# A change to a kernel

A Trainium2 kernel in raw Bass. Each change is traced through the code before it is run; then its result is given, and at the end why.

## The inputs

The reference program's inputs, by name, type and shape:

~~~text
x: float32 [64, 128, 512]
adj: float32 [64, 128, 128]
L0_gnn_n2e_q_w: float32 [512, 512]
L0_gnn_n2e_q_b: float32 [512]
L0_gnn_n2e_k_w: float32 [512, 512]
L0_gnn_n2e_k_b: float32 [512]
L0_gnn_n2e_v_w: float32 [512, 512]
L0_gnn_n2e_v_b: float32 [512]
L0_gnn_e2n_q_w: float32 [512, 512]
L0_gnn_e2n_q_b: float32 [512]
L0_gnn_e2n_k_w: float32 [512, 512]
L0_gnn_e2n_k_b: float32 [512]
L0_gnn_e2n_v_w: float32 [512, 512]
L0_gnn_e2n_v_b: float32 [512]
L0_gnn_norm1_g: float32 [512]
L0_gnn_norm1_b: float32 [512]
L0_gnn_norm2_g: float32 [512]
L0_gnn_norm2_b: float32 [512]
L0_gnn_norm3_g: float32 [512]
L0_gnn_norm3_b: float32 [512]
L0_gnn_ffn_w1: float32 [2048, 512]
L0_gnn_ffn_b1: float32 [2048]
L0_gnn_ffn_w2: float32 [512, 2048]
L0_gnn_ffn_b2: float32 [512]
~~~

## The kernel

This version passes the check below. Parts that the changes do not touch are left out, as marked.

~~~python
from contextlib import ExitStack
import concourse.bass as bass
from concourse import mybir
P = 128
D = 512
C = D // P
B = 64
T = B * P
GB = 4
GT = GB * P
NG = B // GB
H = 8
HD = D // H
FF = 4 * D
FC = FF // P
SCALE = float(HD) ** -0.5
EPS = 1e-5
MASKED = -1e30
LARGEST = 3e38
F32 = mybir.dt.float32
F32R = mybir.dt.float32r
F16 = mybir.dt.float16
BF16 = mybir.dt.bfloat16
ALU = mybir.AluOpType
ACT = mybir.ActivationFunctionType
PROJ = GB + 2 * C
PROJ_BANKS = 4
def key_place(g, u):
    return PROJ * g + 2 + 3 * u - skipped(g, u)
def query_place(g, u):
    return PROJ * g + 3 + 3 * u - skipped(g, u)
def skipped(g, u):
    return 1 if isinstance(g, int) and g == 2 * NG - 1 and u == C - 1 else 0
def value_place(g, b):
    return PROJ * g + (b - 2) * 3 + 4 if b >= 2 else (PROJ * (g - 1) + 10 + 3 * b if not (isinstance(g, int) and g == 0) else b)
UNIT = GB * 2
NORM_TILES = {"dve_scratch": [P, 2 + GB], "moments": [P, GB, 2], "spread": [P, GB], "rstd": [P, GB]}
def wait(engine, semaphore, value):
    if isinstance(value, int) and value <= 0:
        return
    engine.wait_ge(semaphore, value)
def gate(engine, semaphore, value, scratch):
    if not isinstance(value, int):
        engine.wait_ge(semaphore, value)
        engine.memset(scratch, 0.0)
    else:
        engine.wait_ge(semaphore, value)
def pool_gate(engine, semaphore, value, scratch):
    engine.wait_ge(semaphore, value)
    if not isinstance(value, int):
        engine.tensor_tensor(scratch[:, 0:1], scratch[:, 1:2], scratch[:, 2:3], ALU.add)
def over_groups(engine, body, start=0):
    body(start, 0)
    body(start + 1, 1)
    with engine.Fori(start // 2 + 1, (start + NG) // 2 - 1) as i:
        body(2 * i, 0)
        body(2 * i + 1, 1)
    body(start + NG - 2, 0)
    body(start + NG - 1, 1)
def row(vector):
    return vector.rearrange("(a d) -> a d", a=1).to_broadcast([P, D])
class Shared:
    def __init__(self, nc, ctx):
        def sb(n, shape, dtype=F32):
            return ctx.enter_context(nc.sbuf_tensor(n, shape, dtype))
        def sem(n):
            return ctx.enter_context(nc.semaphore(n))
# ... lines 68 to 78 left out
        self.pool_scratch = sb("pool_scratch", [P, 4])
# ... lines 80 to 85 left out
        self.proj_bank, self.score_bank = (
            [ctx.enter_context(nc.psum_tensor(f"{n}{i}", [P, 512], F32)) for i in range(count)]
# ... lines 88 to 91 left out
class FeedForwardWeights:
    def __init__(self, nc, ctx, m, w1, w2, b1):
        with ExitStack() as reused:
            def sb(n, shape, dtype=F32R):
                return reused.enter_context(nc.sbuf_tensor(n, shape, dtype))
            def block_of(n):
                return sb(f"{n}_hi", [P, C, D]), sb(f"{n}_lo", [P, C, D])
# ... lines 99 to 104 left out
        first, second, third = ((m.weight_hi[w], m.weight_lo[w]) for w in "vkq")
# ... lines 106 to 115 left out
        self.arrived = [ctx.enter_context(nc.semaphore(f"ffn_weights_in{i}")) for i in range(2)]
        self.hi_ready, self.ready = (ctx.enter_context(nc.semaphore(f"ffn_weight_{n}")) for n in ("hi_ready", "ready"))
        self.bias_1_in = ctx.enter_context(nc.semaphore("ffn_bias_1_in"))
        self.bias_1, self.bias_1_view = m.feed_forward["bias_1"], b1
        self.nc = nc
    def load_bias(self, sp):
        sp.dma_start(self.bias_1[:], self.bias_1_view).then_inc(self.bias_1_in, 16)
    def load(self, sp, n):
        wait(sp, self.ready, n - 1)
        half = self.raw[:, 2 * (n % 2):2 * (n % 2) + 2, :]
        sp.dma_start(half, self.pieces[n][0]).then_inc(self.arrived[n % 2], 16)
    def high(self, act, n):
        act.wait_ge(self.arrived[n % 2], 16 * (n // 2 + 1))
        half = self.raw[:, 2 * (n % 2):2 * (n % 2) + 2, :]
        self.nc.scalar.copy(self.pieces[n][1], half).then_inc(self.hi_ready, 1)
    def low(self, dve, n):
        _, hi, lo = self.pieces[n]
        dve.wait_ge(self.hi_ready, n + 1)
        half = self.raw[:, 2 * (n % 2):2 * (n % 2) + 2, :]
        self.nc.vector.tensor_tensor(lo, half, hi.bitcast(F32), ALU.subtract).then_inc(self.ready, 1)
def attention_passes(nc, ctx, m, block, passes, feed_forward, nodes_features, residual, identity_in):
    last_group = 2 * NG
    def starts(group):
        return isinstance(group, int) and group == 0
    def ends(group):
        return isinstance(group, int) and group == last_group
    def opens(group):
        return isinstance(group, int) and group % NG == 0 and group < last_group
    def below(group, count):
        return isinstance(group, int) and group < count
    def at(group, value):
        return isinstance(group, int) and group == value
    def over_passes(engine, body):
        for n in range(2):
            def neighbours(group, parity):
                if isinstance(group, int):
                    body(group, parity, (group - 1) // NG, n, (group + 1) // NG)
                else:
                    body(group, parity, n, n, n)
            over_groups(engine, neighbours, n * NG)
        body(last_group, 0, 1, None, None)
    def sb(n, shape, dtype, where):
        return where.enter_context(nc.sbuf_tensor(f"att_{n}", shape, dtype))
    def sem(n):
        return ctx.enter_context(nc.semaphore(f"att_{n}"))
    def bank(n):
        return ctx.enter_context(nc.psum_tensor(f"att_{n}", [P, 512], F32))
    wh, wl, source_raw, source_hi, source_lo = m.weight_hi, m.weight_lo, m.source_raw, m.source_hi, m.source_lo
# ... lines 164 to 170 left out
    pool_scratch = m.pool_scratch
# ... lines 172 to 183 left out
        v_part = [[sb(f"v{i}_{p}", [P, GB, D], BF16, reused) for i in range(3)] for p in range(2)]
        v_rest = sb("v_rest", [P, 2, D], F32, reused)
# ... lines 186 to 196 left out
    constants_in, query_in, adj_in = sem("constants_in"), sem("query_in"), sem("adj_in")
    tokens_in = [sem(f"tokens_in{u}") for u in range(C)]
    source_in, bias_v_in = m.source_in, m.bias_row_in
    weight_hi, weight_lo = sem("weight_hi"), sem("weight_lo")
    zeroed, sp_steps = sem("zeroed"), sem("sp_steps")
    source_hi_ready, source_ready = m.source_hi_ready, m.source_ready
    query_hi_ready, query_ready = sem("query_hi_ready"), sem("query_ready")
    key_half_ready = sem("key_half_ready")
    projected, proj_hi_ready, proj_split = sem("projected"), sem("proj_hi_ready"), sem("proj_split")
    v_middle_ready, values_ready = sem("v_middle_ready"), sem("values_ready")
    mask_ready = sem("mask_ready")
    scored, masked, exped = sem("scored"), sem("masked"), sem("exped")
    p_hi_ready, p_lo_ready, hi_turned, lo_turned = sem("p_hi_ready"), sem("p_lo_ready"), sem("hi_turned"), sem("lo_turned")
    weighed, inverted = sem("weighed"), sem("inverted")
    biased, summed, stats_ready, moments_ready = sem("biased"), sem("summed"), sem("stats_ready"), sem("moments_ready")
    spread_ready, rstd_ready = sem("spread_ready"), sem("rstd_ready")
    centred = sem("centred")
    turned_ready, turned_copied = sem("turned_ready"), sem("turned_copied")
    turned_out = m.turned_out
# ... lines 216 to 220 left out
    out_tokens_view = passes[1]["out_tokens"].rearrange("(b p) d -> p b d", p=P)
    def key_bank(u):
        return proj_bank[(2 + 3 * u) % PROJ_BANKS]
    def query_bank(u):
        return proj_bank[(3 + 3 * u) % PROJ_BANKS]
    def value_bank(g, b):
        return proj_bank[(value_place(g, b) if starts(g) else value_place(1, b)) % PROJ_BANKS]
    def pass_of(group, own):
        return group // NG if isinstance(group, int) else own
    def pair(data, u):
        return data[:, :, u * P:(u + 1) * P]
    def weight_in(sp, n, w):
        sp.dma_start(weight_raw[w][:], passes[n]["w" + w].rearrange("(c p) n -> p c n", p=P)).then_inc(weights_in[w], 16)
    def value_bias_in(sp, n):
        sp.dma_start(bias_v[:], row(passes[n]["bv"])).then_inc(bias_v_in, 16)
    def load_source(sp, g, own):
        sp.wait_ge(source_ready, C * g)
        n = pass_of(g, own)
        if n >= 1:
            for s in turned_out:
                sp.wait_ge(s, 32 * (g - NG + 1))
        sp.dma_start(source_raw[:], source_view[n][:, :, bass.ds((g - n * NG) * GT, GT)]).then_inc(source_in, 16)
    def load_tokens(sp, g, own, u):
        wait(sp, summed, C * (g - 1) + u + 1)
        n = pass_of(g, own)
        sp.dma_start(pair(tokens, u), residual_view[:, bass.ds((g - n * NG) * GB, GB), u * P:(u + 1) * P]).then_inc(tokens_in[u], 16)
    def turn_probabilities(sp, n):
        wait(sp, weighed, n)
        sp.sem_inc(sp_steps, 1)
        sp.wait_ge(p_hi_ready, 2 * n + 2)
        sp.sem_inc(sp_steps, 1)
        sp.dma_start_transpose(pt_hi[:], p_hi[:].rearrange("p j i -> p (j i)")).then_inc(hi_turned, 16)
        sp.wait_ge(p_lo_ready, 2 * n + 2)
        sp.sem_inc(sp_steps, 1)
        sp.dma_start_transpose(pt_lo[:], p_lo[:].rearrange("p j i -> p (j i)")).then_inc(lo_turned, 16)
    def store_turned(sp, g, own, b):
        sp.wait_ge(turned_copied, GB * g + b + 1)
        n = pass_of(g, own)
        sp.dma_start(out_view[n][:, :, bass.ds((g - n * NG) * GT + b * P, P)], turned[:, b % 2]).then_inc(turned_out[b % 2], 16)
    def store_tokens(sp, g, parity):
        sp.wait_ge(centred, GB * g + GB)
        sp.sem_inc(sp_steps, 1)
        sp.dma_start(out_tokens_view[:, bass.ds((g - NG) * GB, GB), :], total[parity][:]).then_inc(tokens_out, 16)
# ... lines 264 to 329 left out
    def copy_turned(act, g, own, b):
        own = pass_of(g, own)
        act.wait_ge(turned_ready, GB * g + b + 1)
        wait(act, turned_out[b % 2], 16 * (2 * g + b // 2))
        for c in range(C):
            last = nc.scalar.activation(turned[:, b % 2, c, :], turn_bank[:, c * P:(c + 1) * P], ACT.Identity,
                                        bias=shift_column[own][:, c:c + 1], scale=gain_column[own][:, c:c + 1])
        last.then_inc(turned_copied, 1)
    @block.scalar
    def _(act):
        act.wait_ge(source_in, 16)
        for c in range(C):
            nc.scalar.copy(source_hi[0][:, c, :], source_raw[:, c, :]).then_inc(source_hi_ready, 1)
        def weights_high(n, w):
            act.wait_ge(weights_in[w], 16 * n + 16)
            for c in range(C):
                nc.scalar.copy(wh[w][:, c, :], weight_raw[w][:, c, :]).then_inc(weight_hi, 1)
        for w in "vkq":
            weights_high(0, w)
        act.wait_ge(constants_in, 9 * 16)
        act.wait_ge(zeroed, 6)
        def value_high(g, parity, b):
            n = value_place(g, b)
            act.wait_ge(projected, n + 1)
            nc.scalar.copy(v_part[parity][0][:, b, :], value_bank(g, b)[:]).then_inc(proj_hi_ready, 1)
        def key_high(g, own, u):
            act.wait_ge(projected, key_place(g, u) + 1)
            nc.scalar.activation(k_hi[0:HD, 0, :], key_bank(u)[0:HD, :], ACT.Identity,
                                 bias=bias_k[own][0:HD, u:u + 1]).then_inc(key_half_ready, 1)
            nc.scalar.activation(k_hi[HD:P, 1, :], key_bank(u)[HD:P, :], ACT.Identity,
                                 bias=bias_k[own][HD:P, u:u + 1]).then_inc(proj_hi_ready, 1)
        def query_high(g, own, u):
            act.wait_ge(projected, query_place(g, u) + 1)
            nc.scalar.activation(q_hi[:], query_bank(u)[:], ACT.Identity, bias=bias_q[own][:, u:u + 1]).then_inc(proj_hi_ready, 1)
        def exponentials(n, side, h):
            for j in range(4 * h, 4 * h + 4):
                act.wait_ge(masked, UNIT * n + j + 1)
                nc.scalar.activation(probs[:, j, :], probs[:, j, :], ACT.Exp, bias=minus_max[:, j:j + 1], scale=-1.0,
                                     accum_out=row_sum[:, side, j:j + 1]).then_inc(exped, 1)
        def probabilities_high(n, h):
            if h == 0:
                wait(act, hi_turned, 16 * n)
            act.wait_ge(exped, UNIT * n + 4 * h + 4)
            nc.scalar.copy(p_hi[:, 4 * h:4 * h + 4, :], probs[:, 4 * h:4 * h + 4, :]).then_inc(p_hi_ready, 1)
        def split_queries(g):
            act.wait_ge(query_in, 16 * (g - NG) + 16)
            if opens(g):
                act.wait_ge(weight_lo, 6 * C)
            for c in range(C):
                nc.scalar.copy(query_hi[:, c, :], query_raw[:, c, :]).then_inc(query_hi_ready, 1)
        def split_source(g, parity, chunks):
            if chunks[0] == 0:
                act.wait_ge(source_in, 16 * g + 32)
            for c in chunks:
                nc.scalar.copy(source_hi[1 - parity][:, c, :], source_raw[:, c, :]).then_inc(source_hi_ready, 1)
        def softmax(g, u, h):
            n = C * g + u
            exponentials(n, u % 2, h)
        def body(g, parity, before, own, after):
# ... lines 389 to 396 left out
            for u in range(C):
                n = C * g + u - 1
                first = starts(g) and u == 0
                if u == 2 and own != after:
                    act.wait_ge(projected, value_place(g, 3) + 1)
                    if after == 1:
                        weights_high(1, "v")
# ... lines 404 to 439 left out
    def inverse_spread(pool, g):
        pool_gate(pool, moments_ready, GB * g + GB, pool_scratch)
        nc.gpsimd.tensor_scalar(spread[:], moments[:, :, 1], EPS, None, ALU.add).then_inc(spread_ready, 1)
        pool.wait_ge(spread_ready, g + 1)
        nc.gpsimd.tensor_tensor(rstd[:], spread[:], half[:], ALU.pow).then_inc(rstd_ready, 1)
    @block.gpsimd
    def _(pool):
        nc.gpsimd.memset(half[:], -0.5).then_inc(zeroed, 1)
        nc.gpsimd.memset(pool_scratch[:], 0.0).then_inc(zeroed, 1)
        pool.wait_ge(zeroed, 6)
        def value_low(g, parity, b):
            pool_gate(pool, proj_split, value_place(g, b) + 1, pool_scratch)
            nc.gpsimd.tensor_copy(v_part[parity][1][:, b, :], v_rest[:, b % 2, :]).then_inc(v_middle_ready, 1)
            pool.wait_ge(v_middle_ready, GB * g + b + 1)
            nc.gpsimd.tensor_tensor(v_part[parity][2][:, b, :], v_rest[:, b % 2, :], v_part[parity][1][:, b, :],
                                    ALU.subtract).then_inc(values_ready, 1)
        def split_queries(g):
            for c in range(C):
                pool.wait_ge(query_hi_ready, C * (g - NG) + c + 1)
                nc.gpsimd.tensor_tensor(query_lo[:, c, :], query_raw[:, c, :], query_hi[:, c, :].bitcast(F32),
                                        ALU.subtract).then_inc(query_ready, 1)
        def split_source(g, parity, chunks):
            for c in chunks:
                pool.wait_ge(source_hi_ready, C * g + C + c + 1)
                nc.gpsimd.tensor_tensor(source_lo[1 - parity][:, c, :], source_raw[:, c, :],
                                        source_hi[1 - parity][:, c, :].bitcast(F32), ALU.subtract).then_inc(source_ready, 1)
        def add_bias(g, u):
            pool.wait_ge(tokens_in[u], 16 * g + 16)
            nc.gpsimd.tensor_tensor(pair(tokens, u), pair(tokens, u),
                                    bias_v[:, u * P:(u + 1) * P].rearrange("p (o d) -> p o d", o=1).to_broadcast([P, GB, P]),
                                    ALU.add).then_inc(biased, 1)
        value_low(0, 0, 0)
        pool.wait_ge(bias_v_in, 16)
        add_bias(0, 0)
        def body(g, parity, before, own, after):
            if ends(g):
                return
            value_low(g, parity, 1)
            split_source(g, parity, range(0, 2))
            add_bias(g, 1)
            value_low(g, parity, 2)
            split_source(g, parity, range(2, 4))
            add_bias(g, 2)
            value_low(g, parity, 3)
            if not starts(g):
                inverse_spread(pool, g - 1)
            if own == 1 and after == 1:
                split_queries(g + 1)
            add_bias(g, 3)
            if not at(g, last_group - 1):
                value_low(g + 1, 1 - parity, 0)
                if own != after:
                    pool.wait_ge(bias_v_in, 16 * after + 16)
                add_bias(g + 1, 0)
        over_passes(pool, body)
    def centre(dve, g, parity):
        dve.wait_ge(rstd_ready, g + 1)
        for b in range(GB):
            data = total[parity][:, b, :]
            nc.vector.tensor_scalar(data, data, moments[:, b, 0:1], rstd[:, b:b + 1], ALU.subtract, ALU.mult).then_inc(centred, 1)
    def add_weighed(dve, g, parity, own, u):
        n = C * g + u
        dve.wait_ge(exped, UNIT * (n + 1))
        nc.vector.reciprocal(row_inverse[:, u % 2, :], row_sum[:, u % 2, :]).then_inc(inverted, 1)
        dve.wait_ge(inverted, n + 1)
        dve.wait_ge(weighed, n + 1)
        dve.wait_ge(biased, n + 1)
        if u == 0:
            wait(dve, centred, GB * (g - 1))
            wait(dve, turned_ready, GB * (g - 1))
            if own == 1:
                wait(dve, tokens_out, 16 * (g - 1 - NG))
        for j in range(UNIT):
            b, column = j // 2, u * P + (j % 2) * HD
# ... lines 514 to 525 left out
    def _(dve):
# ... lines 527 to 530 left out
        def weights_low(n, w):
            for c in range(C):
                dve.wait_ge(weight_hi, C * (3 * n + "vkq".index(w)) + c + 1)
                nc.vector.tensor_tensor(wl[w][:, c, :], weight_raw[w][:, c, :], wh[w][:, c, :].bitcast(F32),
                                        ALU.subtract).then_inc(weight_lo, 1)
        for c in range(C):
            dve.wait_ge(source_hi_ready, c + 1)
            nc.vector.tensor_tensor(source_lo[0][:, c, :], source_raw[:, c, :], source_hi[0][:, c, :].bitcast(F32),
                                    ALU.subtract).then_inc(source_ready, 1)
        for w in "vkq":
            weights_low(0, w)
        dve.wait_ge(constants_in, 9 * 16)
        dve.wait_ge(zeroed, 6)
        def value_rest(g, parity, b):
            dve.wait_ge(proj_hi_ready, value_place(g, b) + 1)
            wait(dve, values_ready, GB * g + b - 1)
            nc.vector.tensor_tensor(v_rest[:, b % 2, :], value_bank(g, b)[:], v_part[parity][0][:, b, :],
                                    ALU.subtract).then_inc(proj_split, 1)
        def key_low(g, own, u):
            dve.wait_ge(key_half_ready, C * g + u + 1)
            nc.vector.scalar_tensor_tensor(k_lo[0:HD, 0, :], key_bank(u)[0:HD, :], bias_k[own][0:HD, u:u + 1],
                                           k_hi[0:HD, 0, :].bitcast(F32), ALU.add, ALU.subtract)
            dve.wait_ge(proj_hi_ready, key_place(g, u) + 1)
            nc.vector.scalar_tensor_tensor(k_lo[HD:P, 1, :], key_bank(u)[HD:P, :], bias_k[own][HD:P, u:u + 1],
                                           k_hi[HD:P, 1, :].bitcast(F32), ALU.add, ALU.subtract).then_inc(proj_split, 1)
        def query_low(g, own, u):
            dve.wait_ge(proj_hi_ready, query_place(g, u) + 1)
            nc.vector.scalar_tensor_tensor(q_lo[:], query_bank(u)[:], bias_q[own][:, u:u + 1], q_hi[:].bitcast(F32),
                                           ALU.add, ALU.subtract).then_inc(proj_split, 1)
        def mask_and_maximum(n, first):
            if first is not None:
                dve.wait_ge(mask_ready, first + 1)
            wait(dve, p_lo_ready, 2 * n)
            for h in range(2):
                gate(dve, scored, 2 * n + h + 1, dve_scratch[:, h:h + 1])
                for j in range(4):
                    nc.vector.tensor_tensor_reduce(
                        out=probs[:, 4 * h + j, :], in0=score_bank[h][:, j * P:(j + 1) * P],
                        in1=mask[:, 2 * h + j // 2, :], scale=-SCALE, scalar=LARGEST, op0=ALU.add, op1=ALU.min,
                        accum_out=minus_max[:, 4 * h + j:4 * h + j + 1]).then_inc(masked, 1)
        def probabilities_low(n, h):
            if h == 0:
                wait(dve, lo_turned, 16 * n)
            dve.wait_ge(p_hi_ready, 2 * n + h + 1)
            nc.vector.tensor_tensor(p_lo[:, 4 * h:4 * h + 4, :], probs[:, 4 * h:4 * h + 4, :], p_hi[:, 4 * h:4 * h + 4, :],
                                    ALU.subtract).then_inc(p_lo_ready, 1)
        def first_queries():
            for c in range(C):
                dve.wait_ge(query_hi_ready, c + 1)
                nc.vector.tensor_tensor(query_lo[:, c, :], query_raw[:, c, :], query_hi[:, c, :].bitcast(F32),
                                        ALU.subtract).then_inc(query_ready, 1)
        def body(g, parity, before, own, after):
            if ends(g):
                n = C * g - 1
                mask_and_maximum(n, None)
                for h in range(2):
                    probabilities_low(n, h)
                feed_forward.low(dve, 2)
                feed_forward.low(dve, 3)
                return
            for u in range(C):
                n = C * g + u - 1
                first = starts(g) and u == 0
                if first:
                    value_rest(0, 0, 0)
                    value_rest(0, 0, 1)
                else:
                    mask_and_maximum(n, g if u == 1 else None)
                if u == 0:
                    dve.wait_ge(adj_in, 16 * g + 16)
                    wait(dve, masked, UNIT * C * g)
                    nc.vector.tensor_scalar(mask[:], adj[:], 0.0, MASKED, ALU.is_le, ALU.mult).then_inc(mask_ready, 1)
                    if not first:
                        value_rest(g, parity, 1)
                elif u < C - 1:
                    value_rest(g, parity, u + 1)
                elif not at(g, last_group - 1):
                    value_rest(g + 1, 1 - parity, 0)
                if not first:
                    probabilities_low(n, 0)
                    probabilities_low(n, 1)
                key_low(g, own, u)
                query_low(g, own, u)
                if u == 2 and not starts(g):
                    centre(dve, g - 1, 1 - parity)
                if u == 2 and own != after:
                    if after == 1:
                        weights_low(1, "v")
                    else:
                        feed_forward.low(dve, 0)
                        feed_forward.low(dve, 1)
                if u < 2:
                    if not starts(g):
                        add_weighed(dve, g - 1, 1 - parity, before, u + 2)
# ... lines 625 to 631 left out
    def turn(pe, g, parity, b):
        pe.wait_ge(centred, GB * g + b + 1)
        wait(pe, turned_copied, GB * g + b)
        for c in range(C):
            last = nc.tensor.transpose(turn_bank[:, c * P:(c + 1) * P], total[parity][:, b, c * P:(c + 1) * P], identity[:])
        last.then_inc(turned_ready, 1)
    def weigh(pe, g, parity, u):
        n = C * g + u
        if u == 0:
            pe.wait_ge(values_ready, GB * g + GB)
        wait(pe, summed, n)
        pe.wait_ge(hi_turned, 16 * (n + 1))
        pe.wait_ge(lo_turned, 16 * (n + 1))
# ... lines 645 to 648 left out
            out = out_bank[:, j * HD:(j + 1) * HD]
            products = ((hi, v[0]), (hi, v[1]), (hi, v[2]), (lo, v[0]), (lo, v[1]))
            for i, (p, value) in enumerate(products):
                last = nc.tensor.matmul(out, p, value, start=(i == 0), stop=(i == len(products) - 1))
        last.then_inc(weighed, 1)
    @block.tensor
    def _(pe):
        def parts(a, b):
            return ((a[0], b[0]), (a[0], b[1]), (a[1], b[0]))
        def project(place, bank, products, chunks=range(C)):
            if chunks[0] == 0:
                wait(pe, proj_split, place - PROJ_BANKS + 1)
            for c in chunks:
                for i, (stationary, moving) in enumerate(products(c)):
                    last = nc.tensor.matmul(bank[:], stationary, moving, start=(c == 0 and i == 0), stop=(c == C - 1 and i == 2))
            if chunks[-1] == C - 1:
                last.then_inc(projected, 1)
        def values(g, parity, own, b, midway=None):
            if b == 0:
                pe.wait_ge(source_ready, C * g + C)
            x = [s[parity] for s in (source_hi, source_lo)]
            for c in range(C):
                if opens(g) and b == 0:
                    pe.wait_ge(weight_lo, 3 * C * own + c + 1)
                project(value_place(g, b), value_bank(g, b), lambda c: parts([s[:, c, b * P:(b + 1) * P] for s in x],
                                                                          [w[:, c, :] for w in (wh["v"], wl["v"])]), range(c, c + 1))
                if midway is not None and c == 1:
                    turn(pe, *midway)
        def keys(g, parity, own, u):
            if opens(g) and u == 0:
                pe.wait_ge(weight_lo, 3 * C * own + 2 * C)
            x = [s[parity] for s in (source_hi, source_lo)]
            project(key_place(g, u) + skipped(g, u), key_bank(u), lambda c: parts([w[:, c, u * P:(u + 1) * P] for w in (wh["k"], wl["k"])],
                                                                  [s[:, c, :] for s in x]))
        def queries(g, parity, own, u):
            if u == 0:
                if own == 1:
                    pe.wait_ge(query_ready, C * (g - NG) + C)
                if opens(g):
                    pe.wait_ge(weight_lo, 3 * C * own + 3 * C)
            x = (query_hi, query_lo) if own == 1 else [s[parity] for s in (source_hi, source_lo)]
            project(query_place(g, u) + skipped(g, u), query_bank(u), lambda c: parts([w[:, c, u * P:(u + 1) * P] for w in (wh["q"], wl["q"])],
                                                                      [s[:, c, :] for s in x]))
        def scores(g, u, h):
            if starts(g) and u == 0:
                pe.wait_ge(zeroed, 6)
                pe.wait_ge(constants_in, 9 * 16)
            if h == 0:
                pe.wait_ge(proj_split, query_place(g, u) + 1)
            for i in range(2):
                b = 2 * h + i
                products = parts([q[:, b * P:(b + 1) * P] for q in (q_hi, q_lo)],
                                 [k[:, :, b * P:(b + 1) * P] for k in (k_hi, k_lo)])
                for n, (q, k) in enumerate(products):
                    last = nc.tensor.matmul(
                        score_bank[h][:, 2 * i * P:2 * (i + 1) * P].rearrange("p (s j) -> p s j", s=2), q, k,
                        start=(n == 0), stop=(n == 2))
            last.then_inc(scored, 1)
# ... lines 707 to 737 left out
    def store_final_tokens(sp):
        store_tokens(sp, final, 1)
        sp.wait_ge(turned_ready, GB * last_group)
        sp.wait_ge(tokens_out, 16 * NG)
    return {
        "weigh_last": lambda pe, u: weigh(pe, final, 1, u),
        "turn": lambda pe, b: turn(pe, final, 1, b),
        "copy_turned": lambda act, b: copy_turned(act, final, 1, b),
        "store": lambda sp, b: store_turned(sp, final, 1, b),
        "store_tokens": store_final_tokens,
        "add_last": lambda dve, u: add_weighed(dve, final, 1, 1, u),
        "centre": lambda dve: centre(dve, final, 1),
        "inverse_spread": lambda pool: inverse_spread(pool, final),
        "early_tokens_stored": (tokens_out, 16 * (NG - 1)),
        "banks_free": ((proj_split, PROJ * last_group), (masked, UNIT * C * last_group)),
        "residual_biased": (biased, GB * last_group),
    }
def feed_forward_pass(nc, ctx, m, block, weights, attention, source, nodes, x, b2, node_gain, node_shift, gain, shift, out):
    def starts(group):
        return isinstance(group, int) and group == 0
    def ends(group):
        return isinstance(group, int) and group == NG
    def whole(group):
        return not (isinstance(group, int) and group >= NG - 1)
    def sem(n):
        return ctx.enter_context(nc.semaphore(f"ffn_{n}"))
# ... lines 764 to 770 left out
    pool_scratch = m.pool_scratch
# ... lines 772 to 778 left out
    before = 2 * NG
# ... lines 780 to 791 left out
    AHEAD = 4
    WEIGH = (0, 2)
    CENTRE = 4
    TURNS = 8
    SPLIT = 8
    @block.sync
    def _(sp):
        sp.wait_ge(*attention["residual_biased"])
        sp.dma_start(bias_2[:], row(b2)).then_inc(m.bias_row_in, 16)
        for tile, data in ((node_gain_row[:], row(node_gain)), (shift_row[:], row(node_shift))):
            sp.dma_start(tile, data).then_inc(node_rows_in, 16)
        def load_source(g):
            wait(sp, source_ready, C * (before + g))
            for s in m.turned_out:
                sp.wait_ge(s, 32 * (NG + g + 1))
            sp.dma_start(source_raw[:], source_view[:, :, bass.ds(g * GT, GT)]).then_inc(source_in, 16)
        for n in range(AHEAD, len(weights.pieces)):
            weights.load(sp, n)
        for b in range(GB):
            attention["store"](sp, b)
        attention["store_tokens"](sp)
        def body(g, parity):
            if isinstance(g, int) and g == 1:
                sp.wait_ge(bias_joined, 1)
                sp.wait_ge(weights.ready, len(weights.pieces))
                for tile, data in ((gain_row, row(gain)), (shift_row[:], row(shift))):
                    sp.dma_start(tile, data).then_inc(m.norm_in, 16)
            if whole(g) and not starts(g):
                load_source(g + 1)
            if not starts(g):
                for b in range(GB):
                    n = GB * (g - 1) + b
                    if b < 2 and isinstance(g, int) and g == 1:
                        sp.wait_ge(m.turned_out[b], 32 * before)
                    if b >= 2:
                        if ends(g) and b % 2 == 1:
                            sp.wait_ge(odd_step, 3)
                        else:
                            sp.wait_ge(topped, GB * (g - 1) + (1 if ends(g) else b - 1))
                    sp.dma_start(x_tile[:, b % 2, :], x_view[:, (g - 1) * GB + b, :] if isinstance(g, int)
                                 else x_view[:, bass.ds((g - 1) * GB + b, 1), :].rearrange("p b d -> p (b d)")).then_inc(x_in[b % 2], 16)
                if ends(g):
                    for b in range(GB):
                        sp.wait_ge(centred, 2 * GB * (g - 1) + GB + b + 1)
                        sp.dma_start(out_view[:, (g - 1) * GB + b, :], tokens[:, b, :]).then_inc(last_stored, 16)
                    return
                wait(sp, centred, 2 * GB * g)
                sp.dma_start(out_view[:, bass.ds((g - 1) * GB, GB), :], tokens[:]).then_inc(stored, 16)
            if not ends(g):
                wait(sp, stored, 16 * g)
                sp.dma_start(tokens[:], nodes_view[:, bass.ds(g * GB, GB), :]).then_inc(tokens_in, 16)
        over_groups(sp, body)
        body(NG, 0)
        sp.wait_ge(stored, 16 * (NG - 1))
        sp.wait_ge(last_stored, 16 * GB)
    @block.scalar
    def _(act):
        act.wait_ge(weights.bias_1_in, 16)
        def hidden_high(g, c):
            act.wait_ge(activated, FC * g + c + 1)
            nc.scalar.copy(hidden_hi[:, c % 2, :], hidden[:, c % 2, :]).then_inc(hidden_hi_ready, 1)
        def body(g, parity):
            for c in range(FC):
                act.wait_ge(raised, FC * g + c + 1)
                wait(act, hidden_ready, FC * g + c - 1)
                nc.scalar.activation(hidden[:, c % 2, :], up_bank[c % 2][:], ACT.Gelu,
                                     bias=bias_1[:, c:c + 1]).then_inc(activated, 1)
                hidden_high(g, c)
                if starts(g) and AHEAD + c < len(weights.pieces):
                    if AHEAD + c == len(weights.pieces) - 2:
                        act.wait_ge(*attention["early_tokens_stored"])
                    weights.high(act, AHEAD + c)
                if SPLIT <= c < SPLIT + C and whole(g):
                    if c == SPLIT:
                        act.wait_ge(source_in, 16 * (before + g) + 32)
                    nc.scalar.copy(source_hi[1 - parity][:, c - SPLIT, :], source_raw[:, c - SPLIT, :]).then_inc(source_hi_ready, 1)
                if starts(g) and TURNS <= c < TURNS + GB:
                    attention["copy_turned"](act, c - TURNS)
        over_groups(act, body)
# ... lines 871 to 899 left out
        def inverse_spread(g, norm):
            n = 2 * g + norm
            pool_gate(pool, moments_ready, GB * (n + 1), pool_scratch)
            nc.gpsimd.tensor_scalar(spread[:], moments[:, :, 1], EPS, None, ALU.add).then_inc(spread_ready, 1)
            pool.wait_ge(spread_ready, n + 1)
            nc.gpsimd.tensor_tensor(rstd[:], spread[:], half[:], ALU.pow).then_inc(rstd_ready, 1)
# ... lines 906 to 937 left out
        def moments_of(g, norm, b):
            n = 2 * GB * g + GB * norm + b + 1
            nc.vector.bn_stats(stats[:, b, :], tokens[:, b, :]).then_inc(stats_ready, 1)
            gate(dve, stats_ready, n, dve_scratch[:, b:b + 1])
            nc.vector.bn_aggr(moments[:, b, :], stats[:, b, :]).then_inc(moments_ready, 1)
        def centre(g, norm):
            dve.wait_ge(rstd_ready, 2 * g + norm + 1)
            for b in range(GB):
                nc.vector.tensor_scalar(tokens[:, b, :], tokens[:, b, :], moments[:, b, 0:1], rstd[:, b:b + 1],
                                        ALU.subtract, ALU.mult).then_inc(centred, 1)
        def finish():
            g = NG - 1
            def second_moments(n, b):
                dve.wait_ge(centred, 2 * GB * g + GB)
                if b % 2 == 0:
                    dve.wait_ge(topped, GB * g + b // 2 + 1)
                else:
                    dve.wait_ge(odd_step, 3 * (b // 2) + 3)
                nc.vector.bn_stats(stats[:, b, :], tokens[:, b, :]).then_inc(stats_ready, 1)
                dve.wait_ge(stats_ready, 2 * GB * g + GB + n + 1)
                nc.vector.bn_aggr(moments[:, b, :], stats[:, b, :]).then_inc(moments_ready, 1)
# ... lines 959 to 1019 left out
    def _(pe):
        for semaphore, value in attention["banks_free"]:
            pe.wait_ge(semaphore, value)
        def parts(a, b):
            return ((a[0], b[0]), (a[0], b[1]), (a[1], b[0]))
        def up(g, parity, c):
            if c == 0:
                pe.wait_ge(source_ready, C * (before + g) + C)
            if starts(g) and c % 4 == 0:
                pe.wait_ge(weights.ready, c + 2)
            wait(pe, activated, FC * g + c - 1)
            products = [p for k in range(C)
                        for p in parts([w[:, k, (c % 4) * P:(c % 4 + 1) * P] for w in weights.w1[c // 4]],
                                       [s[parity][:, k, :] for s in (source_hi, source_lo)])]
            for i, (w, s) in enumerate(products):
                last = nc.tensor.matmul(up_bank[c % 2][:], w, s, start=(i == 0), stop=(i == len(products) - 1))
            last.then_inc(raised, 1)
        def down(g, c):
            if starts(g) and c % 4 == 0:
                pe.wait_ge(weights.ready, c + 4)
            pe.wait_ge(hidden_ready, FC * g + c + 1)
            if c == 0:
                wait(pe, summed, GB * g)
            for b in range(GB):
                products = parts([h[:, c % 2, b * P:(b + 1) * P] for h in (hidden_hi, hidden_lo)],
                                 [w[:, c % 4, :] for w in weights.w2[c // 4]])
                for i, (h, w) in enumerate(products):
                    last = nc.tensor.matmul(down_bank[b][:], h, w, start=(c == 0 and i == 0), stop=(c == FC - 1 and i == 2))
                if c == FC - 1:
                    last.then_inc(lowered, 1)
        def body(g, parity):
            for c in range(FC):
                if not ends(g):
                    up(g, parity, c)
                if starts(g) and TURNS <= c < TURNS + GB:
                    attention["turn"](pe, c - TURNS)
                if c > 0 and not ends(g):
                    down(g, c - 1)
                if starts(g) and c in WEIGH:
                    attention["weigh_last"](pe, 2 + WEIGH.index(c))
                if c == 0 and not starts(g):
                    down(g - 1, FC - 1)
        over_groups(pe, body)
        body(NG, 0)
def build(nc, xt, x, adj_t, adj, ident, n2e, e2n, ffn, scratch, out):
    with ExitStack() as ctx:
        m = Shared(nc, ctx)
        weights = FeedForwardWeights(nc, ctx, m, ffn["w1"], ffn["w2"], ffn["b1"])
        block = ctx.enter_context(nc.Block())
        last_norm = attention_passes(nc, ctx, m, block, (
            {"source": xt, "adjacency": adj_t, "out_features": scratch["edges_t"], **n2e},
            {"source": scratch["edges_t"], "query_source": xt, "adjacency": adj, "out_features": scratch["nodes_t"],
             "out_tokens": scratch["nodes"], **e2n}), weights, scratch["nodes_t"], x, ident)
        feed_forward_pass(nc, ctx, m, block, weights, last_norm, scratch["nodes_t"], scratch["nodes"], x,
                          ffn["b2"], ffn["node_gain"], ffn["node_shift"], ffn["gain"], ffn["shift"], out)
def kernel(**inputs):
# ... lines 1076 to 1078 left out
    def weights_t(name):
        return np.ascontiguousarray(np.asarray(inputs["L0_gnn_" + name]).T)
    def vector(name):
        return np.ascontiguousarray(inputs["L0_gnn_" + name])
    def columns(name):
        return np.ascontiguousarray(vector(name).reshape(-1, P).T)
# ... lines 1085 to 1106 left out
    for name, array in arrays.items():
        a[name] = nc.dram_tensor(f"in_{name}", array.shape, mybir.dt.from_np(array.dtype), kind="ExternalInput").ap()
    out = nc.dram_tensor("out", (T, D), F32, kind="ExternalOutput").ap()
    scratch = {"edges_t": nc.dram_tensor("edges_t", (D, T), F32).ap(),
               "nodes_t": nc.dram_tensor("nodes_t", (D, T), F32).ap(),
               "nodes": nc.dram_tensor("nodes", (T, D), F32).ap()}
    def side(s):
        names = {"wq": "q_w", "wk": "k_w", "wv": "v_w", "bq": "q_b", "bk": "k_b", "bv": "v_b", "gain": "norm_g", "shift": "norm_b"}
        return {role: a[f"{s}_{n}"] for role, n in names.items()}
# ... lines 1116 to 1121 left out
~~~

## The check

Each version is built for the chip and then run in the instruction-level simulator with its race detector on. The run must end, and the outputs must be finite and agree with the reference within bounds. A version can fail by a data race, a semaphore race, a deadlock, NaN or inf, wrong values, a read of memory that it has not written, or a refusal by the build. The simulator fills memory that was never written with NaN and refuses most reads of bytes that still belong to an earlier tile. The race detector takes semaphore waits and drains, with what follows from them, as order. Queue order serves between TensorE's matmuls and transposes, except in the row-tile case below; on another engine it does not order a compute instruction's write after an earlier compute instruction's read, whatever the distance. It also counts as data races, when nothing orders them, two engines on one PSUM bank and 32-partition quadrant, reads included; two matmuls from different row tiles of one tiling mode into one bank and quadrant; and two Pool instructions in which different Q7 cores both read or both write the same 16 partitions, the cores being counted from each operand's start partition. A wait on an engine's compute instruction covers its earlier compute instructions. Most reads of SBUF or PSUM bytes last written under another tensor's name are refused, padding included.

## Change 1, to the kernel above

~~~diff
--- before.py
+++ after.py
@@ -31,6 +31,8 @@
     return PROJ * g + 3 + 3 * u - skipped(g, u)
 def skipped(g, u):
     return 1 if isinstance(g, int) and g == 2 * NG - 1 and u == C - 1 else 0
+def split_count(g, u, queries):
+    return 2 * C * g + 2 * u + queries + 1
 def value_place(g, b):
     return PROJ * g + (b - 2) * 3 + 4 if b >= 2 else (PROJ * (g - 1) + 10 + 3 * b if not (isinstance(g, int) and g == 0) else b)
 UNIT = GB * 2
@@ -203,6 +205,7 @@
     query_hi_ready, query_ready = sem("query_hi_ready"), sem("query_ready")
     key_half_ready = sem("key_half_ready")
     projected, proj_hi_ready, proj_split = sem("projected"), sem("proj_hi_ready"), sem("proj_split")
+    v_high_ready, v_rest_ready = sem("v_high_ready"), sem("v_rest_ready")
     v_middle_ready, values_ready = sem("v_middle_ready"), sem("values_ready")
     mask_ready = sem("mask_ready")
     scored, masked, exped = sem("scored"), sem("masked"), sem("exped")
@@ -351,7 +354,8 @@
         def value_high(g, parity, b):
             n = value_place(g, b)
             act.wait_ge(projected, n + 1)
-            nc.scalar.copy(v_part[parity][0][:, b, :], value_bank(g, b)[:]).then_inc(proj_hi_ready, 1)
+            wait(act, values_ready, GB * g + b - 1)
+            nc.scalar.copy(v_rest[:, b % 2, :], value_bank(g, b)[:]).then_inc(proj_hi_ready, 1)
         def key_high(g, own, u):
             act.wait_ge(projected, key_place(g, u) + 1)
             nc.scalar.activation(k_hi[0:HD, 0, :], key_bank(u)[0:HD, :], ACT.Identity,
@@ -448,11 +452,16 @@
         nc.gpsimd.memset(pool_scratch[:], 0.0).then_inc(zeroed, 1)
         pool.wait_ge(zeroed, 6)
         def value_low(g, parity, b):
-            pool_gate(pool, proj_split, value_place(g, b) + 1, pool_scratch)
-            nc.gpsimd.tensor_copy(v_part[parity][1][:, b, :], v_rest[:, b % 2, :]).then_inc(v_middle_ready, 1)
+            pool_gate(pool, proj_hi_ready, value_place(g, b) + 1, pool_scratch)
+            rest = v_rest[:, b % 2, :]
+            high, middle, low = (part[:, b, :] for part in v_part[parity])
+            nc.gpsimd.tensor_copy(high, rest).then_inc(v_high_ready, 1)
+            pool.wait_ge(v_high_ready, GB * g + b + 1)
+            nc.gpsimd.tensor_tensor(rest, rest, high, ALU.subtract).then_inc(v_rest_ready, 1)
+            pool_gate(pool, v_rest_ready, GB * g + b + 1, pool_scratch)
+            nc.gpsimd.tensor_copy(middle, rest).then_inc(v_middle_ready, 1)
             pool.wait_ge(v_middle_ready, GB * g + b + 1)
-            nc.gpsimd.tensor_tensor(v_part[parity][2][:, b, :], v_rest[:, b % 2, :], v_part[parity][1][:, b, :],
-                                    ALU.subtract).then_inc(values_ready, 1)
+            nc.gpsimd.tensor_tensor(low, rest, middle, ALU.subtract).then_inc(values_ready, 1)
         def split_queries(g):
             for c in range(C):
                 pool.wait_ge(query_hi_ready, C * (g - NG) + c + 1)
@@ -480,9 +489,9 @@
             value_low(g, parity, 2)
             split_source(g, parity, range(2, 4))
             add_bias(g, 2)
-            value_low(g, parity, 3)
             if not starts(g):
                 inverse_spread(pool, g - 1)
+            value_low(g, parity, 3)
             if own == 1 and after == 1:
                 split_queries(g + 1)
             add_bias(g, 3)
@@ -541,11 +550,6 @@
             weights_low(0, w)
         dve.wait_ge(constants_in, 9 * 16)
         dve.wait_ge(zeroed, 6)
-        def value_rest(g, parity, b):
-            dve.wait_ge(proj_hi_ready, value_place(g, b) + 1)
-            wait(dve, values_ready, GB * g + b - 1)
-            nc.vector.tensor_tensor(v_rest[:, b % 2, :], value_bank(g, b)[:], v_part[parity][0][:, b, :],
-                                    ALU.subtract).then_inc(proj_split, 1)
         def key_low(g, own, u):
             dve.wait_ge(key_half_ready, C * g + u + 1)
             nc.vector.scalar_tensor_tensor(k_lo[0:HD, 0, :], key_bank(u)[0:HD, :], bias_k[own][0:HD, u:u + 1],
@@ -591,28 +595,19 @@
             for u in range(C):
                 n = C * g + u - 1
                 first = starts(g) and u == 0
-                if first:
-                    value_rest(0, 0, 0)
-                    value_rest(0, 0, 1)
-                else:
+                if not first:
                     mask_and_maximum(n, g if u == 1 else None)
                 if u == 0:
                     dve.wait_ge(adj_in, 16 * g + 16)
                     wait(dve, masked, UNIT * C * g)
                     nc.vector.tensor_scalar(mask[:], adj[:], 0.0, MASKED, ALU.is_le, ALU.mult).then_inc(mask_ready, 1)
-                    if not first:
-                        value_rest(g, parity, 1)
-                elif u < C - 1:
-                    value_rest(g, parity, u + 1)
-                elif not at(g, last_group - 1):
-                    value_rest(g + 1, 1 - parity, 0)
+                if u == 2 and not starts(g):
+                    centre(dve, g - 1, 1 - parity)
                 if not first:
                     probabilities_low(n, 0)
                     probabilities_low(n, 1)
                 key_low(g, own, u)
                 query_low(g, own, u)
-                if u == 2 and not starts(g):
-                    centre(dve, g - 1, 1 - parity)
                 if u == 2 and own != after:
                     if after == 1:
                         weights_low(1, "v")
@@ -655,9 +650,9 @@
     def _(pe):
         def parts(a, b):
             return ((a[0], b[0]), (a[0], b[1]), (a[1], b[0]))
-        def project(place, bank, products, chunks=range(C)):
+        def project(bank_free, bank, products, chunks=range(C)):
             if chunks[0] == 0:
-                wait(pe, proj_split, place - PROJ_BANKS + 1)
+                wait(pe, *bank_free)
             for c in chunks:
                 for i, (stationary, moving) in enumerate(products(c)):
                     last = nc.tensor.matmul(bank[:], stationary, moving, start=(c == 0 and i == 0), stop=(c == C - 1 and i == 2))
@@ -667,10 +662,16 @@
             if b == 0:
                 pe.wait_ge(source_ready, C * g + C)
             x = [s[parity] for s in (source_hi, source_lo)]
+            if b == 2 and starts(g):
+                bank_free = (proj_hi_ready, value_place(0, 0) + 1)
+            elif b >= 2:
+                bank_free = (proj_split, split_count(g, b - 2, 1) - 2)
+            else:
+                bank_free = (proj_split, 0 if starts(g) else split_count(g - 1, b + 2, 1) - 2)
             for c in range(C):
                 if opens(g) and b == 0:
                     pe.wait_ge(weight_lo, 3 * C * own + c + 1)
-                project(value_place(g, b), value_bank(g, b), lambda c: parts([s[:, c, b * P:(b + 1) * P] for s in x],
+                project(bank_free, value_bank(g, b), lambda c: parts([s[:, c, b * P:(b + 1) * P] for s in x],
                                                                           [w[:, c, :] for w in (wh["v"], wl["v"])]), range(c, c + 1))
                 if midway is not None and c == 1:
                     turn(pe, *midway)
@@ -678,7 +679,7 @@
             if opens(g) and u == 0:
                 pe.wait_ge(weight_lo, 3 * C * own + 2 * C)
             x = [s[parity] for s in (source_hi, source_lo)]
-            project(key_place(g, u) + skipped(g, u), key_bank(u), lambda c: parts([w[:, c, u * P:(u + 1) * P] for w in (wh["k"], wl["k"])],
+            project((proj_hi_ready, key_place(g, u) + skipped(g, u) - PROJ_BANKS + 1), key_bank(u), lambda c: parts([w[:, c, u * P:(u + 1) * P] for w in (wh["k"], wl["k"])],
                                                                   [s[:, c, :] for s in x]))
         def queries(g, parity, own, u):
             if u == 0:
@@ -687,14 +688,14 @@
                 if opens(g):
                     pe.wait_ge(weight_lo, 3 * C * own + 3 * C)
             x = (query_hi, query_lo) if own == 1 else [s[parity] for s in (source_hi, source_lo)]
-            project(query_place(g, u) + skipped(g, u), query_bank(u), lambda c: parts([w[:, c, u * P:(u + 1) * P] for w in (wh["q"], wl["q"])],
+            project((proj_split, split_count(g, u, 0) - 2), query_bank(u), lambda c: parts([w[:, c, u * P:(u + 1) * P] for w in (wh["q"], wl["q"])],
                                                                       [s[:, c, :] for s in x]))
         def scores(g, u, h):
             if starts(g) and u == 0:
                 pe.wait_ge(zeroed, 6)
                 pe.wait_ge(constants_in, 9 * 16)
             if h == 0:
-                pe.wait_ge(proj_split, query_place(g, u) + 1)
+                pe.wait_ge(proj_split, split_count(g, u, 1))
             for i in range(2):
                 b = 2 * h + i
                 products = parts([q[:, b * P:(b + 1) * P] for q in (q_hi, q_lo)],
@@ -749,7 +750,7 @@
         "centre": lambda dve: centre(dve, final, 1),
         "inverse_spread": lambda pool: inverse_spread(pool, final),
         "early_tokens_stored": (tokens_out, 16 * (NG - 1)),
-        "banks_free": ((proj_split, PROJ * last_group), (masked, UNIT * C * last_group)),
+        "banks_free": ((proj_split, 2 * C * last_group), (proj_hi_ready, PROJ * last_group), (masked, UNIT * C * last_group)),
         "residual_biased": (biased, GB * last_group),
     }
 def feed_forward_pass(nc, ctx, m, block, weights, attention, source, nodes, x, b2, node_gain, node_shift, gain, shift, out):
~~~

### Trace

1. The hunks, in order.
- `split_count(g,u,queries)`, new: counts key and query splits only.
- Semaphores `v_high_ready`, `v_rest_ready` added.
- `value_high` (Activation): waits `values_ready`, writes fp32 `v_rest[:, b % 2]` instead of `v_part[parity][0]`.
- `value_low` (Pool): gate moves to `proj_hi_ready`; makes high, remainder in place, middle, low.
- Pool `body`: `inverse_spread(g - 1)` goes ahead of `value_low(g, parity, 3)`.
- Vector: `value_rest` and its calls removed, with the `proj_hi_ready` and `values_ready` waits in it.
- Vector `body`: `centre` moves ahead of `probabilities_low`.
- `project` takes a `(semaphore, value)` pair; values, keys, queries and `scores` get new counts.
- `banks_free` gains `proj_hi_ready`.

2. Places and banks. `PROJ = 4 + 8 = 12`. Group 0 runs v0 0, v1 1, k0 2, q0 3, v2 4, k1 5, q1 6, v3 7, k2 8, q2 9, v(1,0) 10, k3 11, q3 12, v(1,1) 13, k(1,0) 14. The bank is place mod 4, so the previous tenant is place − 4. `proj_split` now rises only in `key_low` and `query_low`: key (g,u) gives 8g+2u+1, query gives 8g+2u+2, which is `split_count`.

3. Do value projections wait for the right tenant? v2 of group 0 follows v0: `proj_hi_ready` ≥ 1, correct. v2 of group g follows q3 of g−1, whose count is 8(g−1)+8 = 8g; `split_count(g, 0, 1) - 2` = 8g. v3 follows q0, count 8g+2; the formula gives 8g+2. v(g,0) follows q1 of g−1, count 8(g−1)+4; `split_count(g - 1, 2, 1) - 2` gives that. v(g,1) follows q2, 8(g−1)+6; it matches. For g = 0, b < 2 the value is 0 and `wait` returns. The same expressions hold for a symbolic middle group.

4. Keys: tenants of 14, 5, 8, 11 are v(1,0), v1, v2, v3, all values. Only Activation reads a value bank now, so `proj_hi_ready` ≥ place − 3 is enough. At g = 15, u = 3: `key_place` is 190, plus `skipped` 1, minus 3 gives 188; v3 is place 187, count 188. k0 of group 0 gives −1 and is skipped, with no tenant. Closed.

5. Queries: tenants are k3 of g−1, k0, k1, k2, with counts 8g−1, 8g+1, 8g+3, 8g+5. `split_count(g, u, 0) - 2` is 8g+2u−1, the same four. `key_low` has itself waited for both Activation halves, so Vector's count covers the Activation read too. `scores` needs query (g,u): 8g+2u+2, which is `split_count(g, u, 1)`.

6. End counts: 16 groups × 8 = 128 splits, and 16 × 12 = 192 Activation increments; the last query is place 191. `banks_free` asks for 128 and 192. Both are reached exactly.

7. `v_rest` slots. Could Activation overwrite a slot still read by Pool? (g,b) reuses the slot of (g,b−2), whose last reader is `nc.gpsimd.tensor_tensor(low, rest, middle, ...)`, which raises `values_ready` to 4g+b−1. That is the wait. Pool then reads `rest` only after `proj_hi_ready` ≥ place+1, so the first read follows a write under the same name.

8. Inside `value_low`. The in-place subtract writes `rest` after the copy read it; `pool.wait_ge(v_high_ready, GB * g + b + 1)` stands between. The middle copy follows the `v_rest_ready` gate, and low follows `v_middle_ready`. Calls run (0,0), (g,1), (g,2), (g,3), (g+1,0), so all counts are 4g+b+1. The Trainium skill warns that consecutive Pool instructions do not order different Q7 cores; here each core keeps its own partitions and waits stand between anyway. The second symbolic gate writes `pool_scratch` column 0 again, after the `v_high_ready` wait covered the first write. All operands are SBUF, so Pool touches no PSUM.

9. `v_part[parity][0]` changes writer. Can Pool write it while group g−2 is still being weighed? Pool waits on Activation's `proj_hi_ready`, which followed `act.wait_ge(projected, n + 1)` for v(g,0), place 12(g−1)+10. The Tensor issue order is left out, but Vector adds unit (g−2,3) at u = 1 of body g−1 before `query_low(g-1, 2)`; in the same iterations Activation's printed `probabilities_high` waits `hi_turned`, which follows `wait(sp, weighed, n)`. Weighing g−2 thus lies before the v(g,0) projection at u = 2. The same chain replaces the lost `proj_split` cover for the other two parts. The later reader `weigh` waits `values_ready` 4g+4. Its order closes as far as printed.

10. Numerics: rest − bf16(rest) in fp32 is the former bank − high. Only the engine changes, and the mixed fp32/bf16 subtract matches the form used for low.

11. Does Activation's new wait form a cycle with Pool? (g,2) needs Pool's (g,0), made in body g−1. (g,3) needs (g,1), which precedes `split_source`. (g+1,0) needs (g,2); its `projected` already requires `source_ready` for g+1, and Pool makes that in `split_source(2..3)`, after `value_low(g,2)`. (g+1,1) needs (g,3), behind `inverse_spread(g-1)`. That needs moments of g−1; the old `centre` at u = 2 required those from earlier iterations, so Vector produces them by the end of u = 1. No cycle here.

12. `weigh(g,0)` needs `value_low(g,3)`, now behind `inverse_spread(g-1)`, which needs weigh (g−1,3), the preceding unit. Order is consistent.

13. `centre` ahead of `probabilities_low(4g+1)`, `key_low(g,2)` and `query_low(g,2)`: could `rstd_ready` depend on those? Pool must first finish `value_low(g,2)`, `split_source(2..3)` and `add_bias(g,2)`. The last waits tokens loaded after `summed` 4(g−1)+3, from Vector at u = 0. The splits wait on Activation's chunks and a source load. Where Activation issues those chunks, and where Sync issues its loads relative to `turn_probabilities(4g+1)`, is left out. The load's own condition, `source_ready` ≥ C(g+1), is met in body g−1, so nothing printed forces it late. Not closed by a printed line, but no cycle is shown.

14. Data order around the moved `centre`: its write to `total` follows the statistics reads through `stats_ready`, `moments_ready` and `rstd_ready`. Pool's next write of `rstd` waits for later moments on Vector, after `centre`. Other removed Vector waits: `key_low` still follows `mask_and_maximum`, whose `scored` waits cover the old `k_lo` and `q_lo` reads. Closed.

15. Weighing: every bank count matches its tenant, and no race or wrong value appears. The riskiest new access is Activation's fp32 write into `v_rest`, closed by `wait(act, values_ready, GB * g + b - 1)`. The residual risk is a deadlock through the earlier `centre`, in left-out issue orders. The forecast is a pass.

Verdict before the run: it passes the check (chance of passing: 77 in 100).

### Result

The version passed the check. It also gave the right result on a Trainium2 chip.

## Why change 1 passed

A near version failed with a data race:

~~~text
PsumBankConflict: PSUM bank conflict (core 0): PE WRITE(proj0) and the earlier Activation READ(proj0) both use PSUM bank 0, partitions 0-31, and nothing orders them: the earlier instruction is Activation instruction #17 and engine PE is only synchronized with Activation instructions through #16.
Prior Instruction I-1142 : ACT TensorCopy wait:S[att_projected]>=1 out=[dt.float32@att_v_rest_set:[[1024, 128], [1, 512]]] in=[dt.float32@proj0_set:[[512, 128], [1, 512]]]  update:S[att_proj_hi_ready]++1
[cut]
~~~

From that version to this one:

~~~diff
--- before.py
+++ after.py
@@ -663,5 +663,7 @@
                 pe.wait_ge(source_ready, C * g + C)
             x = [s[parity] for s in (source_hi, source_lo)]
-            if b >= 2:
+            if b == 2 and starts(g):
+                bank_free = (proj_hi_ready, value_place(0, 0) + 1)
+            elif b >= 2:
                 bank_free = (proj_split, split_count(g, b - 2, 1) - 2)
             else:
~~~

The place most easily broken is the first reuse of bank 0. `v2` of group 0 has place 4, and its bank last held `v0`, place 0. After the change only Activation reads a value bank, through `nc.scalar.copy(v_rest[:, b % 2, :], value_bank(g, b)[:])`, and `proj_split` no longer counts value splits. The general branch gives `split_count(0, 0, 1) - 2` = 2 − 2 = 0, and `wait` returns on 0, so nothing would order the matmul after that copy.

This version takes `bank_free = (proj_hi_ready, value_place(0, 0) + 1)`, that is `proj_hi_ready` ≥ 1, which Activation raises on finishing that copy. The near version lacked the branch. Its message names the pair: a PE write of `proj0` against Activation #17, a copy from `proj0` to `att_v_rest`. The four source copies and twelve weight copies are #1 to #16, so `value_high(0, 0, 0)` is #17; PE knew Activation only through #16.

The rule, from the check and the message, is that two engines on one PSUM bank and quadrant need an order; the Trainium skill likewise makes such overlap a hardware error. Later value banks follow queries, whose `proj_split` count is right. The chip run reported for this version was correct; no chip run of the near version is shown.

The trace in hindsight. The forecast was right. Step 3 decided it: "`proj_hi_ready` ≥ 1, correct".
Step 4 is false in "At g = 15, u = 3: `key_place` is 190": `skipped` acts at 2·16 − 1 = 31, where the place is 382, the wait is 382 + 1 − 3 = 380, and v3 is place 379.
Step 6 is false in "16 groups × 8 = 128 splits, and 16 × 12 = 192": `last_group` is 32, giving 256 and 384; the last query is place 383. Both conclusions survive.
Step 13 omits the `turned_out` waits of `load_source` in the second pass and rested on left-out issue orders. The run settles its open deadlock doubt for this version. Steps 9 and 12 also leaned partly on unseen Tensor order.

To carry over. When a bank's reader moves to another engine and a shared counter stops counting it, recompute each reuse wait for the first group: a formula that falls to 0 there is no wait, though an earlier tenant may still be being read.
